# Layer-normed gated attention, routed experts, masked cross-attention and output projection

A Trainium2 kernel in raw Bass, and a series of changes to it. Each change is traced through the code, then its result is given.

The kernel keeps the residual rows in `xs` and works through `NG` = 16 groups of 512 rows (`_OUTS` gives 128 × 64 rows). `over_groups` runs a three-stage pipeline in 18 steps: two static steps, a `Fori` that covers steps 2 to 15, and two static steps in which stages whose group is out of range are None. The first pass normalises, computes the gated attention, adds it into `xs` and routes rows to experts; an expert pass then runs two matmul layers over 16 slot groups, and the last pass does cross-attention and the output projection. SP moves data, PE writes PSUM banks, ACT and DVE evacuate them, and Pool does small arithmetic such as the Newton step of each layer norm. Order between engines, and much of the order within one, comes from counted semaphores, most raised once per group, with `hold` adding a wait on `consts` for loop-dependent values.

## The inputs

The reference program's inputs, by name, type and shape:

~~~text
x: float32 [128, 64, 128]
ctx_1024: float32 [128, 64, 128]
fside_1xSxS2_0: float32 [1, 64, 64]
g_xattn: float32 [2]
g_ffn: float32 [2]
L0_xattn_igate_kernel: float32 [384, 4]
L0_xattn_igate_bias: float32 [4]
L0_xattn_fgate_kernel: float32 [384, 4]
L0_xattn_fgate_bias: float32 [4]
L0_xattn_rms_scale: float32 [32]
L0_ffn_wg: float32 [128, 8]
L0_ffn_w1: float32 [8, 128, 512]
L0_ffn_b1: float32 [8, 512]
L0_ffn_w2: float32 [8, 512, 128]
L0_ffn_b2: float32 [8, 128]
L1_xattn_W1: float32 [128, 128]
L1_xattn_b1: float32 [128]
L1_xattn_W2: float32 [128, 128]
L1_xattn_b2: float32 [128]
L1_ffn_CB: float32 [128, 128]
L1_ffn_SCB: float32 [128]
L1_ffn_bias: float32 [128]
~~~

## The kernel

This version passes the check below. Parts that the changes do not touch are left out, as marked.

~~~python
from contextlib import ExitStack
import concourse.bass as bass
from concourse import mybir
F32 = mybir.dt.float32
BF16 = mybir.dt.bfloat16
I32 = mybir.dt.int32
ALU = mybir.AluOpType
ACT = mybir.ActivationFunctionType
AX = mybir.AxisListType.X
P = 128
GT = 4
GW = GT * P
LN_EPS = 1e-5
MASKED = -1e30
def nth(g, k, n):
    return g * n + k
def need(eng, sem, value):
    if isinstance(value, int) and value <= 0:
        return
    eng.wait_ge(sem, value)
def hold(eng, sem, value, go):
    if not isinstance(value, int):
        value = eng.to_reg(value)
        eng.wait_ge(go, 1)
    need(eng, sem, value)
def over_groups(eng, groups, stages, body):
    def step(half, parity, static):
        at = []
        for s in range(stages):
            back = s - parity
            h, q = (half, parity - s) if back <= 0 else (half - (back + 1) // 2, (parity - s) % 2)
            g = h * 2 + q
            at.append(None if static and not 0 <= g < groups else (g, h, q))
        body(at)
    first = (stages - 1 + 1) // 2
    for k in range(2 * first):
        step(k // 2, k % 2, True)
    with eng.Fori(first, groups // 2) as half:
        step(half, 0, False)
        step(half, 1, False)
    for k in range(groups, groups + stages - 1):
        step(k // 2, k % 2, True)
# ... lines 43 to 59 left out
    def dve_stats(self, dve, g, tile):
        for t in range(GT):
            last = dve.bn_stats(self.stats[:, t, :], tile(t))
        last.then_inc(self.stats_done, 1)
        hold(dve, self.stats_done, g + 1, self.go)
        for t in range(GT):
            last = dve.bn_aggr(self.mv[:, t, :], self.stats[:, t, :])
        last.then_inc(self.mv_done, 1)
    def pool_var(self, pool, g):
        hold(pool, self.mv_done, g + 1, self.go)
        pool.tensor_scalar(self.ve[:, :], self.mv[:, :, 1], LN_EPS, None, ALU.add).then_inc(self.ve_done, 1)
    def act_guess(self, act, g):
        act.wait_ge(self.ve_done, g + 1)
        act.activation(self.log[:, :], self.ve[:, :], ACT.Ln).then_inc(self.log_done, 1)
        act.wait_ge(self.log_done, g + 1)
        act.activation(self.y0[:, :], self.log[:, :], ACT.Exp, scale=-0.5).then_inc(self.y0_done, 1)
    def pool_newton(self, pool, g):
        hold(pool, self.y0_done, g + 1, self.go)
        pool.tensor_tensor(self.t[:, 0, :], self.y0[:, :], self.y0[:, :], ALU.mult).then_inc(self.newton, 1)
        hold(pool, self.newton, nth(g, 1, 4), self.go)
        pool.tensor_tensor(self.t[:, 1, :], self.t[:, 0, :], self.ve[:, :], ALU.mult).then_inc(self.newton, 1)
        hold(pool, self.newton, nth(g, 2, 4), self.go)
        pool.tensor_scalar(self.t[:, 2, :], self.t[:, 1, :], -0.5, 1.5, ALU.mult, ALU.add).then_inc(self.newton, 1)
        hold(pool, self.newton, nth(g, 3, 4), self.go)
        pool.tensor_tensor(self.rstd[:, :], self.t[:, 2, :], self.y0[:, :], ALU.mult).then_inc(self.newton, 1)
    def dve_apply(self, dve, g, out, tile):
        dve.wait_ge(self.newton, nth(g, 4, 4))
        for t in range(GT):
            last = dve.tensor_scalar(out(t), tile(t), self.mv[:, t, 0:1], self.rstd[:, t:t + 1],
                                     ALU.subtract, ALU.mult)
        last.then_inc(self.applied, 1)
def flamingo(nc, x, ctx_1024, fside, g_xattn, g_ffn, igate_kernel, igate_bias, fgate_kernel, fgate_bias,
             rms_scale, wg, w1, b1, w2, b2, pw1, pb1, pw2, pb2, CB, SCB, cbias, out):
    NB, S, D = x.shape
    N = NB * S
    NH = igate_kernel.shape[1]
    HD = D // NH
    E = wg.shape[1]
    F = w1.shape[2]
    FC = F // P
    CAP = max((N + E - 1) // E, 4)
    NT = N // P
    NG = N // GW
    BG = GW // S
    R = GT * NH
    HA = HD + 1
    assert D == P and S == P // 2 and CAP == 2 * GW and E * CAP == N and R == 16 and NG == 2 * E
    ctx = ExitStack()
    with ctx:
        def sb(name, shape, dt=F32):
            return ctx.enter_context(nc.sbuf_tensor("s_" + name, shape, dt))
        def sem(name):
            return ctx.enter_context(nc.semaphore(name))
        m_dram = [nc.dram_tensor(f"m_scratch{i}", (2, R * S), F32, kind="Internal").ap() for i in range(2)]
        slots_x = nc.dram_tensor("slots_x", (2 * N, D), F32, kind="Internal").ap()
        slots_y = nc.dram_tensor("slots_y", (N, D), F32, kind="Internal").ap()
# ... lines 116 to 188 left out
        w1_sb = sb("w1_sb", [P, 2, F])
        w2_sb = sb("w2_sb", [P, 2, FC, D])
        xe = sb("xe", [P, 2, GT, D])
        xet = sb("xet", [P, GW])
        ht = sb("ht", [P, 2, FC, GW])
        ye = sb("ye", [P, 2, GT, D])
        yg = sb("yg", [P, 2, GT, D])
# ... lines 196 to 211 left out
        bank = [ctx.enter_context(nc.psum_tensor(f"bank{i}", [P, 512], F32)) for i in range(2)]
        heads = ctx.enter_context(nc.psum_tensor("heads", [P, 4, 512], F32))
        bank += [None] * 4 + [ctx.enter_context(nc.psum_tensor(f"bank{i}", [P, 512], F32)) for i in (6, 7)]
        par_in = sem("par_in")
        iotas = sem("iotas")
        consts = sem("consts")
        dve_setup = sem("dve_setup")
        act_setup = sem("act_setup")
        pe_setup = sem("pe_setup")
# ... lines 221 to 227 left out
        kt_done = sem("kt_done")
        kp_done = sem("kp_done")
        kpt_done = sem("kpt_done")
        gates_ps = sem("gates_ps")
# ... lines 232 to 235 left out
        at_ps = sem("at_ps")
        mrow_done = sem("mrow_done")
        m_out = [sem(f"m_out{i}") for i in range(2)]
        m_in = [sem(f"m_in{i}") for i in range(2)]
# ... lines 240 to 245 left out
        scores_done = sem("scores_done")
        cw_done = sem("cw_done")
        pv_done = sem("pv_done")
        sq_done = sem("sq_done")
        n_done = sem("n_done")
        ss_done = sem("ss_done")
        z_done = sem("z_done")
        z_act = sem("z_act")
        hs_done = sem("hs_done")
        hsw_done = sem("hsw_done")
        x1_done = sem("x1_done")
        xt2_ps = sem("xt2_ps")
        xt2_done = sem("xt2_done")
# ... lines 259 to 269 left out
        xet_done = sem("xet_done")
        h_ps = sem("h_ps")
        h_done = sem("h_done")
        y_ps = sem("y_ps")
        y_done = sem("y_done")
        y_out = [sem(f"y_out{i}") for i in range(2)]
# ... lines 276 to 287 left out
        prt_ps = sem("prt_ps")
        prt_done = sem("prt_done")
        o3_ps = sem("o3_ps")
        o3_steps = sem("o3_steps")
        x3_done = sem("x3_done")
        xb_done = sem("xb_done")
        xt4_ps = sem("xt4_ps")
# ... lines 295 to 306 left out
        def tiles(g):
            return bass.ds(g * GT, GT)
        def xtile(g):
            return lambda t: xs[:, bass.ds(g * GW + t * P, P)]
        def xgroup(g):
            return xs[:, bass.ds(g * GW, GW)]
        def one_row(v):
            return v.rearrange("(a n) -> a n", a=1)
        CONSTS = 23
        block = ctx.enter_context(nc.Block())
        setup_loads = [
# ... lines 318 to 325 left out
            (wg_sb[:, :], wg), (pw1_sb[:, :], pw1), (pw2_sb[:, :], pw2), (cb_sb[:, :], CB),
            (rows[0:E * FC, :], b1.rearrange("e (c f) -> (e c) f", f=P)),
            (rows[32:33, :], one_row(pb1)), (rows[33:34, :], one_row(pb2)), (rows[34:35, :], one_row(SCB)),
            (cbias_b[:, :], one_row(cbias).to_broadcast([P, P])),
            (mask[0:S, :], fside[0]), (mask[S:P, :], fside[0]),
        ]
        PARAMS = 16 * len(setup_loads)
        B1, PB1, PB2, SCBC = 0, 32, 33, 34
        assert E * FC == 32
        @block.sync
        def _(sp):
            def load(g, half, q):
                if not isinstance(g, int) or g >= 2:
                    hold(sp, ct_done, g - 1, consts)
                    hold(sp, vaug_done, g - 1, consts)
                sp.dma_start(xgroup(g).rearrange("p (t d) -> p t d", t=GT), x_rows[:, tiles(g), :]).then_inc(x_in[q], 16)
                sp.dma_start(ctxb[:, q, :, :], ctx_rows[:, tiles(g), :]).then_inc(ctx_in[q], 16)
            def spread_max(g, half, q):
                hold(sp, mrow_done, g + 1, consts)
                sp.dma_start(m_dram[q].rearrange("b (r i) -> r b i", i=S),
                             mrow[:, q, :].rearrange("r (b i) -> r b i", b=2)).then_inc(m_out[q], 16)
                hold(sp, m_out[q], half * 16 + 16, consts)
                hold(sp, l_done, g - 1, consts)
                for b in range(2):
                    sp.dma_start(mb[b * S:(b + 1) * S, q, :],
                                 m_dram[q][b:b + 1, :].to_broadcast([S, R * S])).then_inc(m_in[q], 16)
# ... lines 352 to 374 left out
            def load_w(e, half, q):
                hold(sp, y_ps, e * 2 - 2, consts)
                sp.dma_start(w1_sb[:, q, :], w1_rows[:, e, :]).then_inc(w_in[q], 16)
                sp.dma_start(w2_sb[:, q, :, :], w2_rows[:, e, :, :]).then_inc(w_in[q], 16)
            def load_xe(s, half, q):
                hold(sp, xet_ps, s - 1, consts)
                sp.dma_start(xe[:, q, :, :], slots_rows[:, tiles(s), :]).then_inc(xe_in[q], 16)
            def store_y(s, half, q):
                hold(sp, y_done, s + 1, consts)
                sp.dma_start(y_rows[:, tiles(s), :], ye[:, q, :, :]).then_inc(y_out[q], 16)
# ... lines 385 to 403 left out
            def load_v(g, half, q):
                hold(sp, o3_ps, g - 1, consts)
                sp.dma_start(ctxv[:, q, :, 0:D], ctx_rows[:, tiles(g), :]).then_inc(v_in[q], 16)
                sp.dma_start(kpr[:, q, :], kpt[:, bass.ds(g * GW, GW)]).then_inc(kpr_in[q], 16)
            def store(g, half, q):
                hold(sp, xo_done, g + 1, consts)
                sp.dma_start(out_rows[:, tiles(g), :], xo[:, q, :, :]).then_inc(stored[q], 16)
# ... lines 411 to 421 left out
        def _(pool):
            done = 0
            def step(ins):
                nonlocal done
                done += 1
                ins.then_inc(consts, 1)
                pool.wait_ge(consts, done)
# ... lines 429 to 454 left out
            step(pool.tensor_copy(carry[:, 0, :], carry_i[:, :]))
            assert done == CONSTS
            def first_pass(at):
                one, two, three = at
# ... lines 459 to 492 left out
                    def step(ins):
                        nonlocal k
                        k += 1
                        ins.then_inc(idx_steps, 1)
                        hold(pool, idx_steps, nth(g, k, 11), consts)
# ... lines 498 to 542 left out
        def _(act):
            act.wait_ge(par_in, PARAMS)
            act.activation(tx[:, :], gx[:, :], ACT.Tanh).then_inc(act_setup, 1)
            act.activation(tf[:, :], gf[:, :], ACT.Tanh).then_inc(act_setup, 1)
            def first_pass(at):
                one, two, three = at
                if one:
                    g, half, q = one
                    ln1.act_guess(act, g)
                    act.wait_ge(ct_done, g + 1)
                    act.activation(kt[:, q, :], bank[1][:, :], ACT.Copy).then_inc(kt_done, 1)
                if two:
                    g, half, q = two
                    act.wait_ge(lcap_done, g + 1)
                    act.activation(ex[:, q, :], ex[:, q, :], ACT.Exp).then_inc(ex_done, 1)
                if one:
                    g, half, q = one
                    act.wait_ge(xt1_done, g + 1)
                    act.activation(qt[:, q, :], bank[0][:, :], ACT.Copy).then_inc(qt_done, 1)
                    hold(act, kp_done, g + 1, consts)
                    act.activation(kpt[:, bass.ds(g * GW, GW)], bank[1][:, :], ACT.Identity,
                                   bias=pc[:, 0:1]).then_inc(kpt_done, 1)
                if three:
                    g, half, q = three
                    ln2.act_guess(act, g)
                if one:
                    g, half, q = one
                    act.wait_ge(gate_steps, nth(g, 2, 3))
                    act.activation(eneg[:, :], negabs[:, :], ACT.Exp).then_inc(gate_act, 1)
                    act.wait_ge(gate_act, nth(g, 1, 2))
                    act.activation(softp[:, :], eneg[:, :], ACT.Ln, bias=1.0).then_inc(gate_act, 1)
                if two:
                    g, half, q = two
                    act.wait_ge(n_done, nth(g, 1, 4))
                    act.activation(sq[:, :, :, :],
                                   heads[:, :, 256:256 + GT * HA].rearrange("p h (t d) -> p h t d", d=HA)[:, :, :, 0:HD],
                                   ACT.Square).then_inc(sq_done, 1)
                if three:
                    g, half, q = three
                    act.wait_ge(xt2_ps, g + 1)
                    act.activation(xt2[:, :], bank[7][:, :], ACT.Copy).then_inc(xt2_done, 1)
                if two:
                    g, half, q = two
                    act.wait_ge(z_done, nth(g, 1, 4))
                    act.activation(zz[:, 1, :, :], zz[:, 0, :, :], ACT.Ln).then_inc(z_act, 1)
                    act.wait_ge(z_act, nth(g, 1, 2))
                    act.activation(zz[:, 2, :, :], zz[:, 1, :, :], ACT.Exp, scale=-0.5).then_inc(z_act, 1)
                if one:
                    g, half, q = one
                    act.wait_ge(mtok_done, g + 1)
                    need(act, n_done, nth(g - 2, 1, 4))
                    act.activation(em[:, q, :], mtok[:, :], ACT.Exp, scale=-1.0).then_inc(em_done, 1)
                if three:
                    g, half, q = three
                    act.wait_ge(route, nth(g, 2, 6))
                    act.activation(rt[:, 1, :, :], rt[:, 0, :, :], ACT.Exp).then_inc(route_act, 1)
            act.preload_act_table_set("natural_log_exp_and_others")
            over_groups(act, NG, 3, first_pass)
            def gelu(s, e):
                for c in range(FC):
                    hold(act, h_ps, nth(s, c + 1, FC), consts)
                    if c == 0:
                        hold(act, y_ps, s - 1, consts)
                    col = cols[:, bass.ds(e * FC + c, 1)]
                    act.activation(ht[:, s_par, c, :], heads[:, c, :], ACT.Gelu_apprx_tanh,
                                   bias=col).then_inc(h_done, 1)
            s_par = 0
            for s in range(2):
                s_par = s
                gelu(s, 0)
            with act.Fori(1, E) as e:
                for j in range(2):
                    s_par = j
                    gelu(e * 2 + j, e)
            def last_pass(at):
                one, two, three = at
                if one:
                    g, half, q = one
                    ln3.act_guess(act, g)
                if three:
# ... lines 623 to 626 left out
                    act.activation(pr[:, :, :], sm[:, 1, :, :], ACT.Exp).then_inc(pr_done, 1)
                if one:
                    g, half, q = one
                    act.wait_ge(q3_ps, g + 1)
                    act.activation(qt3[:, :], bank[0][:, :], ACT.Copy).then_inc(q3_done, 1)
                if two:
                    g, half, q = two
                    act.wait_ge(prt_ps, g + 1)
                    act.activation(prt[:, :, :].rearrange("p u n -> p (u n)"), heads[:, 1, 0:2 * P], ACT.Copy).then_inc(prt_done, 1)
                if one:
                    g, half, q = one
                    act.wait_ge(qp_ps, g + 1)
                    act.activation(qp[:, q, :], bank[1][:, :], ACT.Identity, bias=pc[:, 0:1]).then_inc(qp_done, 1)
                if three:
                    g, half, q = three
                    act.wait_ge(xt4_ps, g + 1)
                    act.activation(xt4[:, :], bank[6][:, :], ACT.Copy).then_inc(xt4_done, 1)
            act.preload_act_table_set("natural_log_exp_and_others")
            over_groups(act, NG, 3, last_pass)
        @block.tensor
        def _(pe):
            pe.wait_ge(consts, CONSTS)
            pe.wait_ge(par_in, PARAMS)
            pe.transpose(bank[0][:, 0:40], rows[0:40, :], ident[0:40, 0:40]).then_inc(pe_setup, 1)
            pe.transpose(bank[0][:, 128:256], pw2_sb[:, :], ident[:, :]).then_inc(pe_setup, 1)
            pe.wait_ge(dve_setup, 8)
            pe.matmul(bank[0][:, 256:384], pw1_sb[:, :], pw2t[:, :], start=True, stop=True).then_inc(pe_setup, 1)
            pe.matmul(bank[1][:, 0:1], pw2t[:, :], cols[:, PB1:PB1 + 1], start=True, stop=True).then_inc(pe_setup, 1)
            pe.transpose(bank[1][:, 128:256], cbs[:, :], ident[:, :]).then_inc(pe_setup, 1)
            pe.wait_ge(dve_setup, 11)
            def first_pass(at):
                one, two, three = at
                if one:
                    g, half, q = one
                    pe.wait_ge(ctx_in[q], half * 16 + 16)
                    need(pe, kpt_done, g)
                    for t in range(GT):
                        last = pe.transpose(bank[1][:, t * P:(t + 1) * P], ctxb[:, q, t, :], ident[:, :])
                    last.then_inc(ct_done, 1)
                if two:
                    g, half, q = two
                    pe.wait_ge(qt_done, g + 1)
                    pe.wait_ge(kt_done, g + 1)
                    need(pe, hs_done, g)
                    for h in range(NH):
                        hp = slice(h * HD, (h + 1) * HD)
# ... lines 673 to 677 left out
                if one:
                    g, half, q = one
                    pe.wait_ge(ln1.applied, g + 1)
                    need(pe, qt_done, g)
                    for t in range(GT):
                        last = pe.transpose(bank[0][:, t * P:(t + 1) * P], xn1[:, t, :], ident[:, :])
                    last.then_inc(xt1_done, 1)
                    pe.wait_ge(kt_done, g + 1)
                    pe.matmul(bank[1][:, :], pa[:, :], kt[:, q, :], start=True, stop=True).then_inc(kp_done, 1)
                    pe.wait_ge(qt_done, g + 1)
                    need(pe, mtok_done, g)
                    for t in range(GT):
                        o = bank[6][:, t * 2 * NH:(t + 1) * 2 * NH]
                        pe.matmul(o, qt[:, q, t * P:(t + 1) * P], kq[:, :], start=True, stop=False)
                        last = pe.matmul(o, kt[:, q, t * P:(t + 1) * P], kc[:, :], start=False, stop=True)
                    last.then_inc(gates_ps, 1)
                if three:
                    g, half, q = three
                    pe.wait_ge(ln2.applied, g + 1)
                    need(pe, slot_done, g)
                    for t in range(GT):
                        last = pe.transpose(bank[7][:, t * P:(t + 1) * P], xn2[:, q, t, :], ident[:, :])
                    last.then_inc(xt2_ps, 1)
                if two:
                    g, half, q = two
                    for h in range(NH):
                        hold(pe, cw_done, nth(g, h + 1, NH), consts)
                        for b in range(BG):
                            bp = slice((b % 2) * S, (b % 2 + 1) * S)
                            t = b // 2
                            last = pe.matmul(heads[bp, h, 256 + t * HA:256 + (t + 1) * HA],
                                             cw[bp, h, t, :], vaug[bp, q, t, h, :], start=True, stop=True)
                        last.then_inc(pv_done, 1)
                if one:
                    g, half, q = one
                    pe.wait_ge(gate_steps, nth(g, 3, 3))
                    pe.matmul(bank[6][:, 64:64 + R], tri[:, :], logf[:, :], start=True, stop=True).then_inc(f_ps, 1)
                if three:
                    g, half, q = three
                    pe.wait_ge(xt2_done, g + 1)
                    for t in range(GT):
                        last = pe.matmul(bank[7][:, t * E:(t + 1) * E], xt2[:, t * P:(t + 1) * P], wg_sb[:, :], start=True, stop=True)
                    last.then_inc(logits_ps, 1)
                if one:
                    g, half, q = one
                    pe.wait_ge(a_done, g + 1)
                    pe.transpose(bank[6][0:R, 128:256], am[:, q, :], ident[:, :]).then_inc(at_ps, 1)
                    hold(pe, mrow_done, g + 1, consts)
                    pe.transpose(bank[6][:, 256:256 + R], mrow[:, q, :], ident[0:R, 0:R]).then_inc(mt_ps, 1)
                if three:
                    g, half, q = three
                    pe.wait_ge(onehot_done, g + 1)
                    W = (GT + 1) * E
                    cum = bank[7][:, 128:128 + W]
                    pe.matmul(cum, tri_b[:, :], onehot[:, :, :].rearrange("p t e -> p (t e)"), start=True, stop=False)
                    for t in range(GT):
                        last = pe.matmul(cum[:, (t + 1) * E:W], ones_b[:, :],
                                         onehot[:, t:t + 1, :].to_broadcast([P, GT - t, E]),
                                         start=False, stop=(t == GT - 1))
                    last.then_inc(cum_ps, 1)
            over_groups(pe, NG, 3, first_pass)
            def turn_and_up(s, half, q, wq):
                pe.wait_ge(xe_in[q], half * 16 + 16)
                need(pe, xet_done, s)
                for t in range(GT):
                    last = pe.transpose(bank[0][:, t * P:(t + 1) * P], xe[:, q, t, :], ident[:, :])
                last.then_inc(xet_ps, 1)
                pe.wait_ge(xet_done, s + 1)
                for c in range(FC):
                    need(pe, h_done, nth(s - 1, c + 1, FC))
                    pe.matmul(heads[:, c, :], w1_sb[:, wq, c * P:(c + 1) * P], xet[:, :], start=True, stop=True).then_inc(h_ps, 1)
            def down(s, q, wq):
                pe.wait_ge(h_done, nth(s, FC, FC))
                need(pe, y_done, s)
                for t in range(GT):
                    for c in range(FC):
                        last = pe.matmul(bank[6][:, t * D:(t + 1) * D], ht[:, q, c, t * P:(t + 1) * P], w2_sb[:, wq, c, :],
                                         start=(c == 0), stop=(c == FC - 1))
                last.then_inc(y_ps, 1)
            def expert_quad(quad, first=False):
                for j in range(4):
                    s = quad * 4 + j
                    if j % 2 == 0:
                        pe.wait_ge(w_in[j // 2], quad * 32 + 32)
                    turn_and_up(s, quad * 2 + j // 2, j % 2, j // 2)
                    if not (first and j == 0):
                        down(s - 1, (j - 1) % 2, ((j - 1) % 4) // 2)
            need(pe, hs_done, NG)
            pe.wait_ge(x1_done, NG)
            expert_quad(0, first=True)
            with pe.Fori(1, E // 2) as quad:
                expert_quad(quad)
            down(NG - 1, 1, 1)
            def last_pass(at):
                one, two, three = at
                if two:
                    g, half, q = two
                    pe.wait_ge(qp_done, g + 1)
                    pe.wait_ge(kpr_in[q], half * 16 + 16)
                    need(pe, sm_steps, nth(g - 1, 1, 3))
                    for b in range(BG):
                        u, p, c = b // 4, b // 2 % 2, b % 2
# ... lines 780 to 782 left out
                if one:
                    g, half, q = one
                    pe.wait_ge(ln3.applied, g + 1)
                    need(pe, q3_done, g)
                    for t in range(GT):
                        last = pe.transpose(bank[0][:, t * P:(t + 1) * P], xn3[:, t, :], ident[:, :])
                    last.then_inc(q3_ps, 1)
                if three:
                    g, half, q = three
                    pe.wait_ge(ln4.applied, g + 1)
                    need(pe, xt4_done, g)
                    for t in range(GT):
                        last = pe.transpose(bank[6][:, t * P:(t + 1) * P], xn4[:, t, :], ident[:, :])
                    last.then_inc(xt4_ps, 1)
                if one:
                    g, half, q = one
                    pe.wait_ge(q3_done, g + 1)
                    need(pe, qp_done, g)
                    pe.matmul(bank[1][:, :], pa[:, :], qt3[:, :], start=True, stop=True).then_inc(qp_ps, 1)
                if two:
                    g, half, q = two
                    pe.wait_ge(pr_done, g + 1)
                    need(pe, prt_done, g)
                    for u in range(2):
                        last = pe.transpose(heads[:, 1, u * P:(u + 1) * P],
                                            pr[:, 2 * u:2 * u + 2, :].rearrange("p c k -> p (c k)"), ident[:, :])
                    last.then_inc(prt_ps, 1)
                    hold(pe, prt_done, g + 1, consts)
                    pe.wait_ge(v_in[q], half * 16 + 16)
                    need(pe, x3_done, g)
                    for b in range(BG):
                        u, p, c = b // 4, b // 2 % 2, b % 2
                        t = b // 2
                        cp = slice(c * S, (c + 1) * S)
                        last = pe.matmul(heads[cp, 2 + t // 2, (t % 2) * (D + 1):(t % 2 + 1) * (D + 1)],
                                         prt[cp, u, p * S:(p + 1) * S], ctxv[cp, q, t, :], start=True, stop=True)
                    last.then_inc(o3_ps, 1)
                if three:
                    g, half, q = three
                    pe.wait_ge(xt4_done, g + 1)
                    need(pe, xo_done, g)
                    for t in range(GT):
                        last = pe.matmul(bank[7][:, t * D:(t + 1) * D], xt4[:, t * P:(t + 1) * P], cbt[:, :], start=True, stop=True)
                    last.then_inc(f_out_ps, 1)
            over_groups(pe, NG, 3, last_pass)
        @block.vector
        def _(dve):
            dve.wait_ge(par_in, PARAMS)
            dve.tensor_tensor(kc[:, :], kk[:, :], kv[:, :], ALU.add).then_inc(dve_setup, 1)
            dve.wait_ge(act_setup, 2)
            dve.tensor_scalar(rmsw[:, :], rmsb[:, :], 1.0, tx[:, 0:1], ALU.add, ALU.mult).then_inc(dve_setup, 1)
            dve.wait_ge(dve_setup, 2)
            dve.tensor_copy(head_w[:, :].rearrange("p (h d) -> p h d", h=NH),
                            rmsw[:, :].unsqueeze(1).to_broadcast([P, NH, HD])).then_inc(dve_setup, 1)
            dve.tensor_scalar(fbias[:, :], cbias_b[:, :], tf[:, 1:2], None, ALU.mult).then_inc(dve_setup, 1)
            dve.wait_ge(pe_setup, 2)
            dve.tensor_copy(cols[:, :], bank[0][:, 0:40]).then_inc(dve_setup, 1)
            dve.tensor_copy(pw2t[:, :], bank[0][:, 128:256]).then_inc(dve_setup, 1)
            dve.wait_ge(dve_setup, 5)
            dve.tensor_scalar(scb_t[:, :], cols[:, SCBC:SCBC + 1], 1.0 / 127.0, tf[:, 1:2], ALU.mult, ALU.mult).then_inc(dve_setup, 1)
            dve.wait_ge(dve_setup, 7)
            dve.tensor_scalar(cbs[:, :], cb_sb[:, :], scb_t[:, 0:1], None, ALU.mult).then_inc(dve_setup, 1)
            dve.wait_ge(pe_setup, 5)
            dve.tensor_copy(pa[:, :], bank[0][:, 256:384]).then_inc(dve_setup, 1)
            dve.tensor_tensor(pc[:, :], bank[1][:, 0:1], cols[:, PB2:PB2 + 1], ALU.add).then_inc(dve_setup, 1)
            dve.tensor_copy(cbt[:, :], bank[1][:, 128:256]).then_inc(dve_setup, 1)
            def first_pass(at):
                one, two, three = at
                if one:
                    g, half, q = one
                    hold(dve, x_in[q], half * 16 + 16, consts)
                    ln1.dve_stats(dve, g, xtile(g))
                if two:
                    g, half, q = two
                    dve.wait_ge(l_done, g + 1)
                    e3 = ex[:, q, :].rearrange("p (r i) -> p r i", i=S)
                    dve.tensor_tensor(e3, e3, cap[:, :].unsqueeze(1).to_broadcast([P, R, S]), ALU.min).then_inc(lcap_done, 1)
                if one:
                    g, half, q = one
                    need(dve, xt1_done, g)
                    ln1.dve_apply(dve, g, lambda t: xn1[:, t, :], xtile(g))
                if three:
                    g, half, q = three
                    hold(dve, x1_done, g + 1, consts)
                    ln2.dve_stats(dve, g, xtile(g))
                if two:
                    g, half, q = two
                    dve.wait_ge(ex_done, g + 1)
                    e4 = ex[:, q, :].rearrange("p (t h i) -> p t h i", t=GT, h=NH)
                    for h in range(NH):
                        dve.wait_ge(scores_done, nth(g, h + 1, NH))
                        need(dve, pv_done, nth(g - 1, h + 1, NH))
                        dve.scalar_tensor_tensor(out=cw[:, h, :, :],
                                                 in0=heads[:, h, 0:GT * S].rearrange("p (t i) -> p t i", t=GT),
                                                 scalar=float(HD) ** -0.5, in1=e4[:, :, h, :],
                                                 op0=ALU.mult, op1=ALU.mult).then_inc(cw_done, 1)
                if one:
                    g, half, q = one
                    dve.wait_ge(gates_ps, g + 1)
                    dve.tensor_tensor(gates[:, :, :].rearrange("p k (t h) -> p k t h", t=GT),
                                      bank[6][:, 0:2 * R].rearrange("p (t k h) -> p k t h", t=GT, k=2),
# ... lines 884 to 910 left out
                if one:
# ... lines 912 to 914 left out
                    dve.wait_ge(gate_copy, g + 1)
                    need(dve, l_done, g - 1)
                    dve.tensor_tensor(am[:, q, :], gates[:, 0, :], fcum[:, :], ALU.subtract).then_inc(a_done, 1)
                if two:
# ... lines 919 to 922 left out
                    dve.scalar_tensor_tensor(out=zz[:, 0, :, :], in0=ss[:, :, :], scalar=1.0 / HD, in1=nn[:, 2, :, :],
                                             op0=ALU.mult, op1=ALU.add).then_inc(z_done, 1)
                if one:
                    g, half, q = one
                    dve.wait_ge(at_ps, g + 1)
                    if not isinstance(g, int) or g >= 2:
                        dve.wait_ge(m_out[q], half * 16)
                    dve.tensor_tensor_scan(mrow[:, q, :], reset[:, :], bank[6][0:R, 128:256], 0.0, ALU.add, ALU.max).then_inc(mrow_done, 1)
                if three:
                    g, half, q = three
# ... lines 933 to 941 left out
                    dve.wait_ge(route, nth(g, 3, 6))
                    need(dve, idx_steps, nth(g - 1, 11, 11))
                    dve.tensor_reduce(rs[:, 1, :], rt[:, 2, :, :], AX, ALU.max).then_inc(route, 1)
                    dve.wait_ge(route, nth(g, 4, 6))
# ... lines 946 to 951 left out
                if two:
                    g, half, q = two
                    dve.wait_ge(z_act, nth(g, 2, 2))
                    dve.tensor_tensor(zz[:, 3, :, :], zz[:, 2, :, :], zz[:, 2, :, :], ALU.mult).then_inc(z_done, 1)
                    dve.wait_ge(z_done, nth(g, 2, 4))
                    dve.scalar_tensor_tensor(out=zz[:, 4, :, :], in0=zz[:, 3, :, :], scalar=-0.5, in1=zz[:, 0, :, :],
                                             op0=ALU.mult, op1=ALU.mult).then_inc(z_done, 1)
                    dve.wait_ge(z_done, nth(g, 3, 4))
                    dve.scalar_tensor_tensor(out=zz[:, 5, :, :], in0=zz[:, 4, :, :], scalar=1.5, in1=zz[:, 2, :, :],
                                             op0=ALU.add, op1=ALU.mult).then_inc(z_done, 1)
                    dve.wait_ge(z_done, nth(g, 4, 4))
                    for h in range(NH):
                        last = dve.tensor_tensor(hs[:, q, :, h * HD:(h + 1) * HD],
# ... lines 965 to 981 left out
                if two:
                    g, half, q = two
                    dve.wait_ge(hsw_done, g + 1)
                    dve.tensor_tensor(xgroup(g), xgroup(g), hs[:, q, :, :].rearrange("p t d -> p (t d)"), ALU.add).then_inc(x1_done, 1)
            gate_copy = sem("gate_copy")
            slot_steps = sem("slot_steps")
            dve.wait_ge(consts, CONSTS)
            over_groups(dve, NG, 3, first_pass)
            dve.wait_ge(par_in, PARAMS + 16 * E)
            def evac_x(s):
                dve.wait_ge(xet_ps, s + 1)
                need(dve, h_ps, nth(s - 1, FC, FC))
                dve.tensor_copy(xet[:, :], bank[0][:, :]).then_inc(xet_done, 1)
            def evac_y(s, q, e):
                dve.wait_ge(y_ps, s + 1)
                if not isinstance(s, int) or s >= 2:
                    dve.wait_ge(y_out[q], (e if q == 0 or True else e) * 16)
                dve.tensor_tensor(ye[:, q, :, :], bank[6][:, :].rearrange("p (t d) -> p t d", t=GT),
                                  b2b[:, bass.ds(e, 1), :].to_broadcast([P, GT, D]), ALU.add).then_inc(y_done, 1)
# ... lines 1001 to 1009 left out
            def last_pass(at):
# ... lines 1011 to 1019 left out
                    last.then_inc(x2_done, 1)
                    hold(dve, x2_done, g + 1, consts)
                    ln3.dve_stats(dve, g, xtile(g))
                if two:
                    g, half, q = two
                    dve.wait_ge(s3_ps, g + 1)
                    dve.scalar_tensor_tensor(out=sm[:, 0, :, :], in0=heads[:, 0, 0:GT * S].rearrange("p (c k) -> p c k", k=S),
                                             scalar=float(D) ** -0.5, in1=mask[:, :].unsqueeze(1).to_broadcast([P, GT, S]),
                                             op0=ALU.mult, op1=ALU.add).then_inc(sm_steps, 1)
                    dve.wait_ge(sm_steps, nth(g, 1, 3))
                    dve.tensor_reduce(smx[:, :], sm[:, 0, :, :], AX, ALU.max).then_inc(sm_steps, 1)
                    dve.wait_ge(sm_steps, nth(g, 2, 3))
                    need(dve, pr_done, g)
                    dve.tensor_tensor(sm[:, 1, :, :], sm[:, 0, :, :], smx[:, :].unsqueeze(2).to_broadcast([P, GT, S]),
                                      ALU.subtract).then_inc(sm_steps, 1)
                if three:
                    g, half, q = three
                    hold(dve, x3_done, g + 1, consts)
                    ln4.dve_stats(dve, g, xtile(g))
                if one:
                    g, half, q = one
                    need(dve, q3_ps, g)
                    ln3.dve_apply(dve, g, lambda t: xn3[:, t, :], xtile(g))
                if three:
                    g, half, q = three
                    need(dve, xt4_ps, g)
                    ln4.dve_apply(dve, g, lambda t: xn4[:, t, :], xtile(g))
                if two:
                    g, half, q = two
                    dve.wait_ge(o3_ps, g + 1)
                    o = heads[:, 2:4, 0:2 * (D + 1)].rearrange("p b (t d) -> p b t d", d=D + 1)
                    dve.reciprocal(rsum[:, 1, :].rearrange("p (b t) -> p b t", b=2), o[:, :, :, D]).then_inc(o3_steps, 1)
                    dve.wait_ge(o3_steps, nth(g, 1, 2))
                    dve.tensor_scalar(smx3[:, :], rsum[:, 1, :], tx[:, 1:2], None, ALU.mult).then_inc(o3_steps, 1)
                    dve.wait_ge(o3_steps, nth(g, 2, 2))
                    for t in range(GT):
                        last = dve.scalar_tensor_tensor(out=xtile(g)(t), in0=o[:, t // 2, t % 2, 0:D], scalar=smx3[:, t:t + 1],
                                                        in1=xtile(g)(t), op0=ALU.mult, op1=ALU.add)
                    last.then_inc(x3_done, 1)
                if three:
                    g, half, q = three
# ... lines 1061 to 1069 left out
_INS = ['x', 'ctx_1024', 'fside_1xSxS2_0', 'g_xattn', 'g_ffn', 'L0_xattn_igate_kernel', 'L0_xattn_igate_bias',
# ... lines 1071 to 1073 left out
_OUTS = [((128, 64, 128), 'float32')]
def kernel(**inputs):
# ... lines 1076 to 1081 left out
    for name in _INS:
        a = _np.ascontiguousarray(inputs[name])
        arrays[f"in_{name}_dram"] = a
        args.append(nc.dram_tensor(f"in_{name}_dram", a.shape, _mybir.dt.from_np(a.dtype), kind="ExternalInput").ap())
    for i, (shape, dtype) in enumerate(_OUTS):
        dt = _mybir.dt.from_np(_np.dtype(dtype))
        args.append(nc.dram_tensor(f"out_{i}_dram", shape, dt, kind="ExternalOutput").ap())
# ... lines 1089 to 1092 left out
~~~

## The check

Each version is built for the chip and then run in the instruction-level simulator with its race detector on. The run must end, and the outputs must be finite and agree with the reference within bounds. A version can fail by a data race (a PSUM bank conflict among them), a semaphore race, a deadlock, NaN or inf, wrong values, a read of memory that it has not written, or a refusal by the build. The simulator fills memory that was never written with NaN and refuses most reads of bytes that still belong to an earlier tile.

## Change 1, to the kernel above

~~~diff
--- before.py
+++ after.py
@@ -19,10 +19,9 @@
         return
     eng.wait_ge(sem, value)
 def hold(eng, sem, value, go):
+    need(eng, sem, value)
     if not isinstance(value, int):
-        value = eng.to_reg(value)
         eng.wait_ge(go, 1)
-    need(eng, sem, value)
 def over_groups(eng, groups, stages, body):
     def step(half, parity, static):
         at = []
@@ -596,7 +595,6 @@
                     g, half, q = three
                     act.wait_ge(route, nth(g, 2, 6))
                     act.activation(rt[:, 1, :, :], rt[:, 0, :, :], ACT.Exp).then_inc(route_act, 1)
-            act.preload_act_table_set("natural_log_exp_and_others")
             over_groups(act, NG, 3, first_pass)
             def gelu(s, e):
                 for c in range(FC):
@@ -641,7 +639,6 @@
                     g, half, q = three
                     act.wait_ge(xt4_ps, g + 1)
                     act.activation(xt4[:, :], bank[6][:, :], ACT.Copy).then_inc(xt4_done, 1)
-            act.preload_act_table_set("natural_log_exp_and_others")
             over_groups(act, NG, 3, last_pass)
         @block.tensor
         def _(pe):
@@ -807,9 +804,9 @@
                         last = pe.transpose(heads[:, 1, u * P:(u + 1) * P],
                                             pr[:, 2 * u:2 * u + 2, :].rearrange("p c k -> p (c k)"), ident[:, :])
                     last.then_inc(prt_ps, 1)
-                    hold(pe, prt_done, g + 1, consts)
+                    pe.wait_ge(prt_done, g + 1)
                     pe.wait_ge(v_in[q], half * 16 + 16)
-                    need(pe, x3_done, g)
+                    hold(pe, x3_done, g, consts)
                     for b in range(BG):
                         u, p, c = b // 4, b // 2 % 2, b % 2
                         t = b // 2
@@ -863,7 +860,6 @@
                     ln1.dve_apply(dve, g, lambda t: xn1[:, t, :], xtile(g))
                 if three:
                     g, half, q = three
-                    hold(dve, x1_done, g + 1, consts)
                     ln2.dve_stats(dve, g, xtile(g))
                 if two:
                     g, half, q = two
@@ -1034,7 +1030,6 @@
                                       ALU.subtract).then_inc(sm_steps, 1)
                 if three:
                     g, half, q = three
-                    hold(dve, x3_done, g + 1, consts)
                     ln4.dve_stats(dve, g, xtile(g))
                 if one:
                     g, half, q = one
~~~

The change reorders hold and drops its to_reg, removes both table preloads, swaps two wait forms in pe's last_pass, and removes dve's x1_done and x3_done waits. Two things are to be checked: whether the writes counted by x1_done have landed in xs when ln2.dve_stats reads them, and whether those counted by x3_done have landed when ln4.dve_stats does.

The add into `xgroup(g)` that raises `x1_done` is the last DVE line of `first_pass`, at stage two; stage three reads that group one step later. While `one` is present, `ln1.dve_stats` lies between them: its four `bn_stats` are queued behind the add, and its `hold` on `stats_done` waits for them. At step 16 `one` is None. Group 14's add was issued in step 15; DVE then waits on `l_done` for group 15, issues one `ALU.min` on `ex`, and `ln2.dve_stats` reads group 14. Pool raises `l_done` for group 15 without having waited for the add or for anything that DVE issues after it, so the read has no wait behind the add.

The VectorE page of the Trainium skill says DRAIN does not make such a read safe. In its measurements one intervening DVE op did, so the `ALU.min` may shield a chip; the race detector wants a semaphore.

The `x3_done` writes of group 15 fall in step 16. In step 17 only `three` is present, and `ln4.dve_stats` opens it without a wait. That second fault lies in `last_pass`, so the first pass breaks earlier.

Verdict: it fails with a data race.

Result: the version failed with a data race.

~~~text
RaceCondition: Single-core race (core 0)
READ(s_xs) without proper synchronization with prior op WRITE(s_xs) which is DVE instruction #907, but this READ is only synchronized with DVE instructions through #906.
Prior Instruction I-3256 : DVE TensorTensor wait:S[hsw_done]>=R[DVE_tmp_2843] out=[dt.float32@s_xs_set:R[DVE_tmp_2820][[8192, 128], [1, 512]]] in=[dt.float32@s_xs_set:R[DVE_tmp_2820][[8192, 128], [1, 512]], dt.float32@s_hs_set:[[1024, 128], [1, 512]]] op=AluOpType.add  update:S[x1_done]++1
Current Instruction I-3261 : DVE BNStats out=[dt.float32@s_ln2_stats_set:[[24, 128], [1, 6]]] in=[dt.float32@s_xs_set+7168:[[8192, 128], [1, 128]]] 
~~~

## Change 2, to the kernel above

~~~diff
--- before.py
+++ after.py
@@ -19,10 +19,9 @@
         return
     eng.wait_ge(sem, value)
 def hold(eng, sem, value, go):
+    need(eng, sem, value)
     if not isinstance(value, int):
-        value = eng.to_reg(value)
         eng.wait_ge(go, 1)
-    need(eng, sem, value)
 def over_groups(eng, groups, stages, body):
     def step(half, parity, static):
         at = []
@@ -583,7 +582,7 @@
                     act.activation(xt2[:, :], bank[7][:, :], ACT.Copy).then_inc(xt2_done, 1)
                 if two:
                     g, half, q = two
-                    act.wait_ge(z_done, nth(g, 1, 4))
+                    act.wait_ge(z_done, nth(g, 1, 5))
                     act.activation(zz[:, 1, :, :], zz[:, 0, :, :], ACT.Ln).then_inc(z_act, 1)
                     act.wait_ge(z_act, nth(g, 1, 2))
                     act.activation(zz[:, 2, :, :], zz[:, 1, :, :], ACT.Exp, scale=-0.5).then_inc(z_act, 1)
@@ -596,13 +595,12 @@
                     g, half, q = three
                     act.wait_ge(route, nth(g, 2, 6))
                     act.activation(rt[:, 1, :, :], rt[:, 0, :, :], ACT.Exp).then_inc(route_act, 1)
-            act.preload_act_table_set("natural_log_exp_and_others")
             over_groups(act, NG, 3, first_pass)
             def gelu(s, e):
                 for c in range(FC):
-                    hold(act, h_ps, nth(s, c + 1, FC), consts)
+                    act.wait_ge(h_ps, nth(s, c + 1, FC))
                     if c == 0:
-                        hold(act, y_ps, s - 1, consts)
+                        need(act, y_ps, s - 1)
                     col = cols[:, bass.ds(e * FC + c, 1)]
                     act.activation(ht[:, s_par, c, :], heads[:, c, :], ACT.Gelu_apprx_tanh,
                                    bias=col).then_inc(h_done, 1)
@@ -641,7 +639,6 @@
                     g, half, q = three
                     act.wait_ge(xt4_ps, g + 1)
                     act.activation(xt4[:, :], bank[6][:, :], ACT.Copy).then_inc(xt4_done, 1)
-            act.preload_act_table_set("natural_log_exp_and_others")
             over_groups(act, NG, 3, last_pass)
         @block.tensor
         def _(pe):
@@ -649,7 +646,7 @@
             pe.wait_ge(par_in, PARAMS)
             pe.transpose(bank[0][:, 0:40], rows[0:40, :], ident[0:40, 0:40]).then_inc(pe_setup, 1)
             pe.transpose(bank[0][:, 128:256], pw2_sb[:, :], ident[:, :]).then_inc(pe_setup, 1)
-            pe.wait_ge(dve_setup, 8)
+            pe.wait_ge(dve_setup, 7)
             pe.matmul(bank[0][:, 256:384], pw1_sb[:, :], pw2t[:, :], start=True, stop=True).then_inc(pe_setup, 1)
             pe.matmul(bank[1][:, 0:1], pw2t[:, :], cols[:, PB1:PB1 + 1], start=True, stop=True).then_inc(pe_setup, 1)
             pe.transpose(bank[1][:, 128:256], cbs[:, :], ident[:, :]).then_inc(pe_setup, 1)
@@ -701,7 +698,7 @@
                 if two:
                     g, half, q = two
                     for h in range(NH):
-                        hold(pe, cw_done, nth(g, h + 1, NH), consts)
+                        pe.wait_ge(cw_done, nth(g, h + 1, NH))
                         for b in range(BG):
                             bp = slice((b % 2) * S, (b % 2 + 1) * S)
                             t = b // 2
@@ -722,7 +719,7 @@
                     g, half, q = one
                     pe.wait_ge(a_done, g + 1)
                     pe.transpose(bank[6][0:R, 128:256], am[:, q, :], ident[:, :]).then_inc(at_ps, 1)
-                    hold(pe, mrow_done, g + 1, consts)
+                    pe.wait_ge(mrow_done, g + 1)
                     pe.transpose(bank[6][:, 256:256 + R], mrow[:, q, :], ident[0:R, 0:R]).then_inc(mt_ps, 1)
                 if three:
                     g, half, q = three
@@ -807,9 +804,9 @@
                         last = pe.transpose(heads[:, 1, u * P:(u + 1) * P],
                                             pr[:, 2 * u:2 * u + 2, :].rearrange("p c k -> p (c k)"), ident[:, :])
                     last.then_inc(prt_ps, 1)
-                    hold(pe, prt_done, g + 1, consts)
+                    pe.wait_ge(prt_done, g + 1)
                     pe.wait_ge(v_in[q], half * 16 + 16)
-                    need(pe, x3_done, g)
+                    hold(pe, x3_done, g, consts)
                     for b in range(BG):
                         u, p, c = b // 4, b // 2 % 2, b % 2
                         t = b // 2
~~~

The change reorders hold, removes both table preloads, rewrites several act and pe waits, and alters the thresholds on z_done and dve_setup. Two things are to be checked: whether z_done can reach nth(g, 1, 5) in every group before act's Ln on zz runs, and whether cbs is fully written when pe transposes it after waiting for dve_setup at 7.

DVE raises `z_done` four times a group: on writing `zz` planes 0, 3, 4 and 5. ACT now waits for `nth(g, 1, 5)`, which is 1 for group 0 and 6 for group 1. After group 0 the count is 4, and plane 0 of group 1 makes it 5. The sixth needs DVE past `dve.wait_ge(z_act, nth(g, 2, 2))`, a value of 4, while ACT has raised 2 and raises the next only after its `Ln`. ACT waits for 6, DVE for 4: a closed circle.

`dve_setup` rises in order through `kc`, `rmsw`, `head_w`, `fbias`, `cols`, `pw2t`, `scb_t` as the seventh and `cbs` as the eighth. At 7 both sides are released together: DVE to write `cbs`, PE to run two matmuls and then transpose `cbs`. `pw2t` and `cols` are ready, but no wait puts the transpose behind the eighth write.

PE reaches this transpose before `over_groups`, and group 1's `z_done` needs PE's first pass, so the unordered read of `cbs` is met first.

Verdict: it fails with a data race.

Result: the version failed with a data race.

~~~text
RaceCondition: Single-core race (core 0)
READ(s_cbs) without proper synchronization with prior op WRITE(s_cbs) which is DVE instruction #8, but this READ is only synchronized with DVE instructions through #7.
Prior Instruction I-2690 : DVE TensorScalarPtr wait:S[dve_setup]>=7 out=[dt.float32@s_cbs_set:[[128, 128], [1, 128]]] in=[dt.float32@s_cb_sb_set:[[128, 128], [1, 128]], dt.float32@s_scb_t_set:[[1, 128], [1, 1]]] op0=AluOpType.mult reverse0=False op1=AluOpType.bypass reverse1=False apply_transpose=False is_tensor_scalar_addr=False is_scalar_tensor_tensor=False is_tensor_tensor_scan=False negate_second_output=False  update:S[dve_setup]++1
[cut]
~~~

## Change 3, to the kernel above

~~~diff
--- before.py
+++ after.py
@@ -641,7 +641,6 @@
                     g, half, q = three
                     act.wait_ge(xt4_ps, g + 1)
                     act.activation(xt4[:, :], bank[6][:, :], ACT.Copy).then_inc(xt4_done, 1)
-            act.preload_act_table_set("natural_log_exp_and_others")
             over_groups(act, NG, 3, last_pass)
         @block.tensor
         def _(pe):
@@ -807,9 +806,9 @@
                         last = pe.transpose(heads[:, 1, u * P:(u + 1) * P],
                                             pr[:, 2 * u:2 * u + 2, :].rearrange("p c k -> p (c k)"), ident[:, :])
                     last.then_inc(prt_ps, 1)
-                    hold(pe, prt_done, g + 1, consts)
+                    pe.wait_ge(prt_done, g + 1)
                     pe.wait_ge(v_in[q], half * 16 + 16)
-                    need(pe, x3_done, g)
+                    hold(pe, x3_done, g, consts)
                     for b in range(BG):
                         u, p, c = b // 4, b // 2 % 2, b % 2
                         t = b // 2
@@ -863,7 +862,6 @@
                     ln1.dve_apply(dve, g, lambda t: xn1[:, t, :], xtile(g))
                 if three:
                     g, half, q = three
-                    hold(dve, x1_done, g + 1, consts)
                     ln2.dve_stats(dve, g, xtile(g))
                 if two:
                     g, half, q = two
@@ -1034,7 +1032,6 @@
                                       ALU.subtract).then_inc(sm_steps, 1)
                 if three:
                     g, half, q = three
-                    hold(dve, x3_done, g + 1, consts)
                     ln4.dve_stats(dve, g, xtile(g))
                 if one:
                     g, half, q = one
~~~

The change removes the table preload before last_pass, swaps two wait forms in pe's last_pass, and removes dve's x1_done and x3_done waits before the layer-norm statistics. Two things are to be checked: whether dve's addition into xgroup(g) has landed when ln2.dve_stats reads it, and whether the writes counted by x3_done have landed when ln4.dve_stats reads xs.

Stage two ends with DVE adding `hs` into `xgroup(g)` and raising `x1_done`; nothing follows it in `first_pass`. For group 14 that is step 15, the last trip of the `Fori`. Step 16 is static with `one` = None, `two` = 15 and `three` = 14. DVE then meets `dve.wait_ge(l_done, g + 1)` for group 15, one `ALU.min` on `ex`, and the `bn_stats` of `ln2` over group 14. In earlier steps the `stats_done` wait of `ln1` covered the add, but it belongs to `one`. Pool raises `l_done` for group 15 without having waited for the add or for anything that DVE issues after it, so this read of `xs` follows the add in issue order alone.

The VectorE page of the Trainium skill denies that issue order makes such a read safe. It measured one intervening op as enough, which the `ALU.min` may be on a chip; the race detector asks for a wait.

Group 15's writes that raise `x3_done` come in step 16 of `last_pass`, and step 17 holds `three` alone, so `ln4.dve_stats` reads them unwaited. `first_pass` runs before it, so the `ln2` read is met first.

Verdict: it fails with a data race.

Result: the version failed with a data race.

~~~text
RaceCondition: Single-core race (core 0)
READ(s_xs) without proper synchronization with prior op WRITE(s_xs) which is DVE instruction #907, but this READ is only synchronized with DVE instructions through #906.
Prior Instruction I-3257 : DVE TensorTensor wait:S[hsw_done]>=R[DVE_tmp_2844] out=[dt.float32@s_xs_set:R[DVE_tmp_2821][[8192, 128], [1, 512]]] in=[dt.float32@s_xs_set:R[DVE_tmp_2821][[8192, 128], [1, 512]], dt.float32@s_hs_set:[[1024, 128], [1, 512]]] op=AluOpType.add  update:S[x1_done]++1
Current Instruction I-3262 : DVE BNStats out=[dt.float32@s_ln2_stats_set:[[24, 128], [1, 6]]] in=[dt.float32@s_xs_set+7168:[[8192, 128], [1, 128]]] 
~~~

## Change 4, to the kernel above

~~~diff
--- before.py
+++ after.py
@@ -19,10 +19,9 @@
         return
     eng.wait_ge(sem, value)
 def hold(eng, sem, value, go):
+    need(eng, sem, value)
     if not isinstance(value, int):
-        value = eng.to_reg(value)
         eng.wait_ge(go, 1)
-    need(eng, sem, value)
 def over_groups(eng, groups, stages, body):
     def step(half, parity, static):
         at = []
@@ -596,7 +595,6 @@
                     g, half, q = three
                     act.wait_ge(route, nth(g, 2, 6))
                     act.activation(rt[:, 1, :, :], rt[:, 0, :, :], ACT.Exp).then_inc(route_act, 1)
-            act.preload_act_table_set("natural_log_exp_and_others")
             over_groups(act, NG, 3, first_pass)
             def gelu(s, e):
                 for c in range(FC):
@@ -641,7 +639,6 @@
                     g, half, q = three
                     act.wait_ge(xt4_ps, g + 1)
                     act.activation(xt4[:, :], bank[6][:, :], ACT.Copy).then_inc(xt4_done, 1)
-            act.preload_act_table_set("natural_log_exp_and_others")
             over_groups(act, NG, 3, last_pass)
         @block.tensor
         def _(pe):
~~~

The change makes hold wait on its own semaphore before go, passes the value without to_reg, and removes both activation-table preloads on act. Two things are to be checked: whether every hold with a loop-dependent value still waits for the intended count before its consumer runs, and whether each activation in first_pass and last_pass runs with a table set that holds its function.

`hold` still issues both waits on the same engine ahead of the consumer. For a loop value, `need` passes the expression to `wait_ge`, the form that `act.wait_ge(ct_done, g + 1)` uses already; integers of 0 or less are skipped as before the edit. These counters only rise here, so waiting for the value first and for `go` second ends in the same state. The `go` count asked is 1, while Pool's setup takes `consts` to 23 one step at a time before the passes, so this second wait cannot block. `hold(dve, x1_done, g + 1, consts)` and `hold(dve, x3_done, g + 1, consts)` keep the count `g + 1`, also in the static steps.

The printed activations of the two passes are `Ln`, `Exp`, `Square`, `Copy` and `Identity`; `Tanh` comes before them and `Gelu_apprx_tanh` between. The ScalarE page of the Trainium skill says a back-end pass places a table load before every activation that needs one. The removed preloads therefore carried no result: each function still finds its set, and no semaphore was raised by them.

Verdict: it passes the check.

Result: the version passed the check.
